# A change to a kernel

A Trainium2 kernel in raw Bass. Each change is traced through the code before it is run; then its result is given, and at the end why.

## The inputs

From the reference program:

~~~python
kernel_name = 'mk_rec_standalone_d1_rec_r8_6c65bb'
~~~

The reference program's inputs, by name, type and shape:

~~~text
r_dense_x: float32 [512, 13]
r_cat_idx: int32 [512, 26]
L0_rec_emb_table: float32 [26, 12500, 128]
L0_rec_Wd1: float32 [13, 512]
L0_rec_bd1: float32 [512]
L0_rec_Wd2: float32 [512, 256]
L0_rec_bd2: float32 [256]
L0_rec_Wdf: float32 [256, 128]
L0_rec_bdf: float32 [128]
L0_rec_Wt1: float32 [479, 1024]
L0_rec_bt1: float32 [1024]
L0_rec_Wt2: float32 [1024, 1024]
L0_rec_bt2: float32 [1024]
L0_rec_Wt3: float32 [1024, 512]
L0_rec_bt3: float32 [512]
L0_rec_Wt4: float32 [512, 256]
L0_rec_bt4: float32 [256]
L0_rec_Wo: float32 [256, 1]
L0_rec_bo: float32 [1]
~~~

## The kernel

This version passes the check below.

~~~python
import concourse.bass as bass
from concourse import mybir
from contextlib import ExitStack
F32 = mybir.dt.float32
F32R = mybir.dt.float32r
I32 = mybir.dt.int32
U32 = mybir.dt.uint32
ALU = mybir.AluOpType
ACT = mybir.ActivationFunctionType
P = 128
N_CAT, N_CONT, E, VOCAB = 26, 13, 128, 12500
BATCH = 512
TILES = BATCH // P
BOT = [N_CONT, 512, 256, E]
NZ = N_CAT + 1
HALF = NZ // 2
PAIRS = NZ * HALF
PAIR_CHUNKS = 3
IC = NZ // PAIR_CHUNKS
PC = IC * HALF
TOP = [PAIRS + E, 1024, 1024, 512, 256]
M1, M2, M3 = (n // P for n in TOP[1:4])
HALF2 = TOP[2] // 2
Q = 4
GROUPS = P // Q
SQ = 32
SETS = 4
SET = P // SETS
BF = P // SET
SET_BLOCKS = 6
BLOCKS = N_CAT
SET_COLUMNS = TILES * SETS * SET_BLOCKS
GROUP_BLOCKS = [4, 3, 4, 2] * 2
NG = len(GROUP_BLOCKS)
GROUP_FROM = [sum(GROUP_BLOCKS[:g]) for g in range(NG)]
ACT_ZT, DVE_ZT = 8, 6
RING = 34
PRODUCTS_1, PRODUCTS_2, PRODUCTS_3 = 6 * PAIR_CHUNKS, 6 * M1, 3 * M2
FEATURES_1 = [{6: [0]}] * 3 + [{}]
FEATURES_2 = [{3: [1], 18: [2], 28: [3], 46: [4]}] * 3 + [{}]
FEATURES_3 = [{1: [5], 8: [6], 12: [7]}] * 2 + [{4: [5], 14: [6]}, {}]
GRAMS_2 = [{10: 0, 34: 1}] * 3 + [{}]
GRAMS_3 = [{5: 2, 15: 3}] * 2 + [{10: 2}, {}]
LATE = TILES - 2
LAYER_4_IN_1 = 4
FIRST_COLUMNS = 2 * SET_BLOCKS
TURN_1, TURN_1B = PRODUCTS_1 - 5, 4
TURN_2 = PRODUCTS_2 // 2 + 6
TURN_2B = 6
TURNS = 5
LAST_TURN = 7
LOADS = [("w2", 0), ("w2", 1), ("w2", 2), ("w1", 0), ("w1", 1), ("w1", 2)] + [("w2", k) for k in range(3, M1)] + [("w3", k) for k in range(0, M2, 2)]
LOADS_12 = PAIR_CHUNKS + M1
IN_FLIGHT = 4
WHOLE_SPLITS = LOADS_12 - 1
SPLITS = [(name, k, 0, TOP[1]) for name, k in LOADS[:WHOLE_SPLITS]]
SPLITS += [("w2", M1 - 1, h * 512, 512) for h in range(2)]
SPLITS += [("w3", k, 0, 512) for k in range(6)]
SPLITS += [("w3", 6, 0, 1024)]
SPLITS_1 = 1 + SPLITS.index(("w1", 2, 0, TOP[1]))
SPLITS_H0, SPLITS_H1 = WHOLE_SPLITS + 5, WHOLE_SPLITS + 8
def split_of_w2(k):
    return max(n for n, s in enumerate(SPLITS) if s[0:2] == ("w2", k))
COLS = {}
_at = 0
for _name, _n in (("bd1", 4), ("bd2", 2), ("bdf", 1), ("bo", 1)):
    COLS[_name] = _at
    _at += _n
N_SMALL = _at
ROW2, ROW3, ROW4, ROWO = 0, TOP[2], TOP[2] + TOP[3], TOP[2] + TOP[3] + TOP[4]
N_ROWS = ROWO + TOP[4]
ROW1 = N_ROWS
def block_column(t, i):
    u, i = divmod(BLOCKS * t + i, BLOCKS // 2)
    if i == SET_BLOCKS:
        return SET_COLUMNS + u
    return 2 * SET_BLOCKS * u + (i if i < SET_BLOCKS else i - 1)
def group_of(i):
    return max(g for g in range(NG) if GROUP_FROM[g] <= i)
def at_least(engine, sem, n):
    if n > 0:
        engine.wait_ge(sem, n)
def build(nc, x_t, cat_idx, emb, small, rows_in, wd1, wd2, wdf, wt1, wt2, wt3, wt4, out):
    ctx = ExitStack()
    with ctx:
        def sb(name, shape, dt=F32, where=ctx):
            return where.enter_context(nc.sbuf_tensor(name, shape, dt))
        def pb(name, shape, dt=F32):
            return ctx.enter_context(nc.psum_tensor(name, shape, dt))
        def sem(name):
            return ctx.enter_context(nc.semaphore(name))
        w1h = sb("w1h", [P, PAIR_CHUNKS, TOP[1]], F32R)
        w2h = sb("w2h", [P, M1, TOP[2]], F32R)
        w3h = sb("w3h", [P, M2, TOP[3]], F32R)
        with ExitStack() as whole:
            w1 = sb("w1", [P, PAIR_CHUNKS, TOP[1]], where=whole)
            w2 = sb("w2", [P, M1, TOP[2]], where=whole)
            w3 = sb("w3", [P, M2, TOP[3]], where=whole)
        w1l = sb("w1l", [P, PAIR_CHUNKS, TOP[1]], F32R)
        w2l = sb("w2l", [P, M1, TOP[2]], F32R)
        w3l = sb("w3l", [P, M2, TOP[3]], F32R)
        w4 = sb("w4", [P, M3, TOP[4]])
        sm = sb("sm", [P, N_SMALL])
        bc = sb("bc", [P, N_ROWS])
        rows = sb("rows", [P, RING, E])
        zt = sb("zt", [P, GROUPS // 2, Q, 32])
        xb = sb("xb", [P, NZ + HALF, SQ])
        xp = sb("xp", [P, NZ, HALF])
        raw = sb("raw", [P, 2, HALF2])
        xth = sb("xth", [P, PAIR_CHUNKS, P], F32R)
        xtl = sb("xtl", [P, PAIR_CHUNKS, P], F32R)
        dense_t = sb("dense_t", [P, BATCH])
        pre = sb("pre", [P, TILES, TOP[1]])
        ident = sb("ident", [P, P])
        row_of = sb("row_of", [P, TILES * BLOCKS], I32)
        a3 = sb("a3", [P, M3, P])
        z4 = sb("z4", [P, 2, TOP[4]])
        logits = sb("logits", [P, P])
        probs = sb("probs", [TILES, P])
        table_warm = sb("table_warm", [P, 1])
        with ExitStack() as start:
            w1d = sb("w1d", [P, TOP[1]], where=start)
            bt1 = sb("bt1", [P, TOP[1]], where=start)
            xc = sb("xc", [N_CONT, BATCH], where=start)
            wd2_sb = sb("wd2_sb", [P, 4, BOT[2]], where=start)
            wdf_sb = sb("wdf_sb", [P, 2, BOT[3]], where=start)
            idx = sb("idx", [P, TILES * BLOCKS], I32, where=start)
            idx_clip = sb("idx_clip", [P, TILES * BLOCKS], I32, where=start)
            idx_neg = sb("idx_neg", [P, TILES * BLOCKS], I32, where=start)
            base = sb("base", [P, TILES * BLOCKS], I32, where=start)
            step = sb("step", [P, SET_COLUMNS], I32, where=start)
            quarter = sb("quarter", [P, 1], where=start)
        a1h = sb("a1h", [P, M1, P], F32R)
        a1l = sb("a1l", [P, M1, P], F32R)
        a2h = sb("a2h", [P, M2, P], F32R)
        a2l = sb("a2l", [P, M2, P], F32R)
        wd1_sb = a3[:].rearrange("p a b -> p (a b)")[0:N_CONT, :]
        flat_pre = pre[:].rearrange("p t n -> p (t n)")
        h1 = flat_pre[:, 0:4 * BATCH].rearrange("p (m b) -> p m b", m=4)
        h2 = flat_pre[:, 4 * BATCH:6 * BATCH].rearrange("p (m b) -> p m b", m=2)
        tp = pb("tp", [P, 2, 512])
        gp = pb("gp", [P, 4, 512])
        mp = pb("mp", [P, 2, 512])
        idx_in = sem("idx_in")
        bottom_in = sem("bottom_in")
        small_in = sem("small_in")
        wd2_in = sem("wd2_in")
        w1d_in = sem("w1d_in")
        bt1_in = sem("bt1_in")
        w4_in = sem("w4_in")
        rows_sem = sem("rows_sem")
        w_mid = sem("w_mid")
        w_in = [sem(f"w_in{n}") for n in range(len(LOADS))]
        step_made = sem("step_made")
        base_made = sem("base_made")
        ident_made = sem("ident_made")
        zeroed = sem("zeroed")
        idx_step = sem("idx_step")
        gathered = [[sem(f"gathered{p}_{g}") for g in range(NG)] for p in range(2)]
        bot_ready = sem("bot_ready")
        bot_out = sem("bot_out")
        pre_ready = sem("pre_ready")
        pre_out = sem("pre_out")
        w_hi = sem("w_hi")
        w_lo = sem("w_lo")
        ft_ready = sem("ft_ready")
        zt_act = sem("zt_act")
        zt_dve = sem("zt_dve")
        gram_ready = sem("gram_ready")
        xb_ready = sem("xb_ready")
        xp_act = sem("xp_act")
        xp_dve = sem("xp_dve")
        pairs_ready = sem("pairs_ready")
        xt_hi = sem("xt_hi")
        xt_lo = sem("xt_lo")
        l1_ready = sem("l1_ready")
        a1_hi = sem("a1_hi")
        a1_lo = sem("a1_lo")
        l2_ready = sem("l2_ready")
        a2_hi = sem("a2_hi")
        a2_lo = sem("a2_lo")
        l3_ready = sem("l3_ready")
        raw_ready = sem("raw_ready")
        turned = sem("turned")
        a3_ready = sem("a3_ready")
        l4_ready = sem("l4_ready")
        z4_ready = sem("z4_ready")
        logits_ready = sem("logits_ready")
        logits_turned = sem("logits_turned")
        probs_ready = sem("probs_ready")
        out_done = sem("out_done")
        def bias(name, m):
            return sm[:, COLS[name] + m:COLS[name] + m + 1]
        def grams_by_column(n):
            return gp[:, 0:2, :].rearrange("p k (g j) -> p j (k g)", j=SQ)[:, 0:n, :]
        def pairs_of(i0, n):
            flat = xb[:].rearrange("p a b -> p (a b)")
            return bass.AP(tensor=flat.tensor, offset=flat.offset + (SQ + 1) * i0 + SQ, ap=[list(flat.ap[0]), [SQ + 1, n], [SQ, HALF]])
        def zt_features(j, f0, f1):
            return zt[:].rearrange("p g q f -> p (g q) f")[:, SET * (j % 2):SET * (j % 2 + 1), f0:f1]
        def transposed(g, n0, nf):
            return gp[:, 2 + g % 2, n0 * SET:(n0 + nf) * SET].rearrange("p (f r) -> p r f", f=nf)
        def split_weights(n):
            name, k, c, size = SPLITS[n]
            if name == "w1":
                return [w[0:PC, k, :] for w in (w1, w1h, w1l)]
            if name == "w2":
                return [w[:, k, c:c + size] for w in (w2, w2h, w2l)]
            return [w[:, k:k + size // 512, :].rearrange("p k n -> p (k n)") for w in (w3, w3h, w3l)]
        def split_bank(n):
            if n >= WHOLE_SPLITS:
                return mp[:, 1 if n < SPLITS_H0 else 0, :]
            rows_of = PC if SPLITS[n][0] == "w1" else P
            return tp[:].rearrange("p k n -> p (k n)")[0:rows_of, :]
        def load_of(n):
            name, k = SPLITS[n][0:2]
            return LOADS.index((name, k - k % 2 if name == "w3" else k))
        block = ctx.enter_context(nc.Block())
        @block.sync
        def _(sp):
            sp.dma_start(idx[:], cat_idx).then_inc(idx_in, 16)
            sp.dma_start(wd1_sb[:], wd1).then_inc(bottom_in, 16)
            sp.dma_start(xc[:], x_t).then_inc(bottom_in, 16)
            sp.dma_start(sm[:], small).then_inc(small_in, 16)
            sp.dma_start(wd2_sb[:].rearrange("p k n -> p (k n)"), wd2).then_inc(wd2_in, 16)
            sp.wait_ge(idx_step, 4)
            sp.dma_start(wdf_sb[:].rearrange("p k n -> p (k n)"), wdf).then_inc(wd2_in, 16)
            def load_to_split(n):
                name, k = LOADS[n]
                if name == "w1":
                    dst, src = w1[0:PC, k, :], wt1[k * PC:(k + 1) * PC, :]
                elif name == "w2":
                    dst, src = w2[:, k, :], wt2[k * P:(k + 1) * P, :]
                else:
                    dst, src = w3[:, k:k + 2, :].rearrange("p k n -> p (k n)"), wt3[:, k // 2, :]
                sp.dma_start(dst, src).then_inc(w_in[n], 16)
            load_to_split(0)
            sp.dma_start(w1d[:], wt1[PAIRS:PAIRS + E, :]).then_inc(w1d_in, 16)
            load_to_split(1)
            sp.dma_start(bt1[:], bass.AP(tensor=rows_in.tensor, offset=rows_in.offset + ROW1, ap=[[0, P], [1, TOP[1]]])).then_inc(bt1_in, 16)
            for n in range(2, LOADS_12):
                if n >= IN_FLIGHT:
                    sp.wait_ge(w_in[n - IN_FLIGHT], 16)
                load_to_split(n)
            sp.wait_ge(gathered[0][NG - 1], 16 * GROUP_BLOCKS[NG - 1])
            for n in range(LOADS_12, LOADS_12 + 2):
                load_to_split(n)
            sp.wait_ge(w_in[LOADS_12], 16)
            sp.dma_start(bc[:], bass.AP(tensor=rows_in.tensor, offset=rows_in.offset, ap=[[0, P], [1, N_ROWS]])).then_inc(rows_sem, 16)
            for n in range(LOADS_12 + 2, len(LOADS)):
                sp.wait_ge(w_in[n - 1], 16)
                load_to_split(n)
            sp.wait_ge(rows_sem, 16)
            sp.wait_ge(w_in[len(LOADS) - 1], 16)
            sp.dma_start(w4[:].rearrange("p k n -> p (k n)"), wt4).then_inc(w4_in, 16)
            sp.wait_ge(probs_ready, 1)
            sp.dma_start(out.rearrange("(t p) c -> t (p c)", p=P), probs[:]).then_inc(out_done, 16)
            sp.wait_ge(out_done, 16)
        @block.gpsimd
        def _(pool):
            pool.iota(step[:], pattern=[[0, SETS * TILES], [VOCAB, SET_BLOCKS]], base=0, channel_multiplier=0).then_inc(step_made, 1)
            pool.memset(ident[:], 0.0).then_inc(ident_made, 1)
            pool.wait_ge(ident_made, 1)
            pool.affine_select(out=ident[:], in_=ident[:], compare_op=ALU.not_equal, fill=1.0, base=0,
                               pattern=[[-1, P]], channel_multiplier=1).then_inc(ident_made, 1)
            pool.wait_ge(idx_step, 4)
            for t in range(TILES):
                for i in range(BLOCKS):
                    n = BLOCKS * t + i
                    if n >= RING:
                        before, was = divmod(n - RING, BLOCKS)
                        pool.wait_ge(ft_ready, NG * before + group_of(was) + 1)
                    if t == 0 and i == SET_BLOCKS:
                        pool.wait_ge(idx_step, 8)
                    c = block_column(t, i)
                    pool.indirect_dma_start(
                        out=rows[:, n % RING, :], out_offset=None, in_=emb.rearrange("c v e -> (c v) e"),
                        in_offset=bass.IndirectOffsetOnAxis(ap=row_of[:, c:c + 1].bitcast(U32), axis=0),
                    ).then_inc(gathered[t % 2][group_of(i)], 16)
        @block.tensor
        def _(pe):
            def bottom():
                pe.wait_ge(bottom_in, 32)
                n = 0
                for m in range(4):
                    at_least(pe, bot_out, n - 1)
                    pe.matmul(mp[:, n % 2, :], wd1_sb[:, m * P:(m + 1) * P], xc[:], start=True, stop=True).then_inc(bot_ready, 1)
                    n += 1
                pe.wait_ge(wd2_in, 32)
                for m in range(2):
                    at_least(pe, bot_out, n - 1)
                    for k in range(4):
                        if m == 0:
                            pe.wait_ge(bot_out, k + 1)
                        last = pe.matmul(mp[:, n % 2, :], wd2_sb[:, k, m * P:(m + 1) * P], h1[:, k, :], start=(k == 0), stop=(k == 3))
                    last.then_inc(bot_ready, 1)
                    n += 1
                for k in range(2):
                    pe.wait_ge(bot_out, 4 + k + 1)
                    last = pe.matmul(mp[:, n % 2, :], wdf_sb[:, k, :], h2[:, k, :], start=(k == 0), stop=(k == 1))
                last.then_inc(bot_ready, 1)
            def dense_products(n):
                t, h = divmod(n, 2)
                if n == 0:
                    pe.wait_ge(bot_out, 7)
                elif n >= 2:
                    pe.wait_ge(pre_out, n - 1)
                pe.matmul(mp[:, (n + 1) % 2, :], dense_t[:, t * P:(t + 1) * P], w1d[:, h * 512:(h + 1) * 512], start=True, stop=True).then_inc(pre_ready, 1)
            def transpose_features(t, g):
                i0, nb = GROUP_FROM[g], GROUP_BLOCKS[g]
                pe.wait_ge(gathered[t % 2][g], 16 * nb * (t // 2 + 1))
                if g == 2:
                    pe.wait_ge(zt_act, ACT_ZT * t + 1)
                elif g == 3:
                    pe.wait_ge(zt_dve, DVE_ZT * t + 2)
                elif g == 4:
                    pe.wait_ge(zt_act, ACT_ZT * t + 3)
                elif g == 5:
                    pe.wait_ge(zt_dve, DVE_ZT * t + 3)
                elif g == 6:
                    pe.wait_ge(zt_act, ACT_ZT * t + 5)
                elif g == 7:
                    pe.wait_ge(zt_dve, DVE_ZT * t + 5)
                for n in range(nb):
                    last = pe.transpose(gp[:, 2 + g % 2, n * P:(n + 1) * P], rows[:, (BLOCKS * t + i0 + n) % RING, :], ident[:])
                last.then_inc(ft_ready, 1)
            def grams(t, j):
                pe.wait_ge(zt_act, ACT_ZT * t + 2 * (j + 1))
                pe.wait_ge(zt_dve, DVE_ZT * t + (1, 3, 4, 6)[j])
                for g in range(GROUPS // SETS * j, GROUPS // SETS * (j + 1)):
                    for q in range(Q):
                        c = SQ * (g % 16)
                        last = pe.matmul(gp[SQ * q:SQ * (q + 1), g // 16, c:c + NZ], zt[:, g % 16, q, :], zt[:, g % 16, q, 0:NZ], start=True, stop=True)
                last.then_inc(gram_ready, 1)
            def transpose_pairs(t):
                for c in range(PAIR_CHUNKS):
                    if c == 0:
                        pe.wait_ge(xp_act, t + 1)
                        pe.wait_ge(xb_ready, 2 * (t + 1))
                    if c == 1:
                        pe.wait_ge(xp_dve, t + 1)
                    src = xp[:, IC * c:IC * (c + 1), :].rearrange("p i d -> p (i d)")
                    last = pe.transpose(gp[0:PC, 1, c * P:(c + 1) * P], src, ident[:])
                last.then_inc(pairs_ready, 1)
            def layer_1(t):
                for n in range(PRODUCTS_1):
                    for g in FEATURES_1[t].get(n, ()):
                        transpose_features(t + 1, g)
                    if n == 0:
                        if t == 0:
                            pe.wait_ge(w_lo, SPLITS_1)
                            pe.wait_ge(pre_out, 2 * TILES)
                        pe.wait_ge(xt_hi, t + 1)
                    if n == 2 * PAIR_CHUNKS:
                        pe.wait_ge(xt_lo, t + 1)
                    if n == LAYER_4_IN_1 and 0 < t <= LATE:
                        layer_4(t - 1)
                    if n == PRODUCTS_1 // 2:
                        at_least(pe, z4_ready, t)
                    if n == TURN_1:
                        if t == 0:
                            pe.wait_ge(w_lo, WHOLE_SPLITS)
                        turn(t, 0)
                    h, r = divmod(n, PRODUCTS_1 // 2)
                    c, part = (r // 2, r % 2) if r < 2 * PAIR_CHUNKS else (r - 2 * PAIR_CHUNKS, 2)
                    a, w = ((xth, w1h), (xth, w1l), (xtl, w1h))[part]
                    last = pe.matmul(mp[:, h, :], a[0:PC, c, :], w[0:PC, c, h * 512:(h + 1) * 512], start=(r == 0), stop=(r == PRODUCTS_1 // 2 - 1))
                    if r == PRODUCTS_1 // 2 - 1:
                        last.then_inc(l1_ready, 1)
            def turn(t, i):
                pe.wait_ge(raw_ready, TURNS * t + i + 1)
                for c in range(4):
                    last = pe.transpose(tp[:, i % 2, c * P:(c + 1) * P], raw[:, i % 2, c * P:(c + 1) * P], ident[:])
                last.then_inc(turned, 1)
            def layer_2(t):
                for n in range(PRODUCTS_2):
                    for g in FEATURES_2[t].get(n, ()):
                        transpose_features(t + 1, g)
                    if n in GRAMS_2[t]:
                        grams(t + 1, GRAMS_2[t][n])
                    if n == TURN_1B:
                        turn(t, 1)
                    if n == TURN_2:
                        turn(t, 2)
                    h, k, part = n // (3 * M1), n % (3 * M1) // 3, n % 3
                    if t == 0 and h == 0 and part == 0:
                        pe.wait_ge(w_lo, 1 + split_of_w2(k))
                    if t == 0 and n == PRODUCTS_2 // 2:
                        pe.wait_ge(w_lo, SPLITS_H0)
                    cols = slice(h * HALF2, (h + 1) * HALF2)
                    if h == 0 and k % 4 == 0 and part == 0:
                        pe.wait_ge(a1_hi, 2 * t + k // 4 + 1)
                    if h == 0 and k % 4 == 0 and part == 2:
                        pe.wait_ge(a1_lo, 2 * t + k // 4 + 1)
                    a, w = ((a1h, w2h), (a1h, w2l), (a1l, w2h))[part]
                    last = pe.matmul(mp[:, h, :], a[:, k, :], w[:, k, cols], start=(k == 0 and part == 0), stop=(k == M1 - 1 and part == 2))
                    if k == M1 - 1 and part == 2:
                        last.then_inc(l2_ready, 1)
            def layer_3(t):
                if t == 0:
                    pe.wait_ge(w_lo, SPLITS_H1)
                for n in range(PRODUCTS_3):
                    if t == 0 and n == 3 * SPLITS[-1][1]:
                        pe.wait_ge(w_lo, len(SPLITS))
                    for g in FEATURES_3[t].get(n, ()):
                        transpose_features(t + 1, g)
                    if n in GRAMS_3[t]:
                        grams(t + 1, GRAMS_3[t][n])
                    if n == TURN_2B:
                        turn(t, 3)
                    k, part = n // 3, n % 3
                    if k % 4 == 0 and part == 0:
                        pe.wait_ge(a2_hi, 2 * t + k // 4 + 1)
                    if k % 4 == 0 and part == 2:
                        pe.wait_ge(a2_lo, 2 * t + k // 4 + 1)
                    a, w = ((a2h, w3h), (a2h, w3l), (a2l, w3h))[part]
                    last = pe.matmul(mp[:, 0, :], a[:, k, :], w[:, k, :], start=(n == 0), stop=(n == PRODUCTS_3 - 1))
                last.then_inc(l3_ready, 1)
            def last_layer_3(t):
                for half in range(2):
                    for h in range(2):
                        for n in range(PRODUCTS_3 // 2):
                            if half == 0 and h == 1 and n == 0:
                                turn(t, 3)
                            if half == 1 and h == 1 and n == LAST_TURN:
                                last_turn(t, 0)
                            k, part = 4 * half + n // 3, n % 3
                            if h == 0 and n == 0:
                                pe.wait_ge(a2_hi, 2 * t + half + 1)
                            if h == 0 and n == 2:
                                pe.wait_ge(a2_lo, 2 * t + half + 1)
                            a, w = ((a2h, w3h), (a2h, w3l), (a2l, w3h))[part]
                            last = pe.matmul(gp[:, 2 + h, 0:TOP[3] // 2], a[:, k, :], w[:, k, h * 2 * P:(h + 1) * 2 * P],
                                             start=(half == 0 and n == 0), stop=(half == 1 and n == PRODUCTS_3 // 2 - 1))
                        if half == 1:
                            last.then_inc(l3_ready, 1)
            def last_turn(t, h):
                pe.wait_ge(raw_ready, TURNS * t + 4 + h + 1)
                for c in range(2):
                    last = pe.transpose(tp[:, h, c * P:(c + 1) * P], raw[:, 0, (2 * h + c) * P:(2 * h + c + 1) * P], ident[:])
                last.then_inc(turned, 1)
            def layer_4(t):
                if t == 0:
                    pe.wait_ge(w4_in, 16)
                for k in range(M3):
                    if t < TILES - 1 and k == 0:
                        pe.wait_ge(a3_ready, t + 1)
                    if t == TILES - 1 and k == 2:
                        last_turn(t, 1)
                    if t == TILES - 1 and k % 2 == 0:
                        pe.wait_ge(a3_ready, t + 1 + k // 2)
                    last = pe.matmul(mp[:, 1, 0:TOP[4]], a3[:, k, :], w4[:, k, :], start=(k == 0), stop=(k == M3 - 1))
                last.then_inc(l4_ready, 1)
            def keep_warm(n):
                pe.matmul(mp[:, 1, 0:n], ident[:], w1d[:, 0:n], start=True, stop=True)
            bottom()
            pe.wait_ge(ident_made, 2)
            transpose_features(0, 0)
            transpose_features(0, 1)
            pe.wait_ge(w1d_in, 16)
            for m in range(2):
                dense_products(m)
            transpose_features(0, 2)
            grams(0, 0)
            transpose_features(0, 3)
            dense_products(2)
            grams(0, 1)
            transpose_features(0, 4)
            for m in range(3, 5):
                dense_products(m)
            transpose_features(0, 5)
            dense_products(5)
            grams(0, 2)
            dense_products(6)
            pe.wait_ge(pre_out, 7)
            keep_warm(512)
            keep_warm(512)
            transpose_features(0, 6)
            keep_warm(512)
            transpose_features(0, 7)
            keep_warm(256)
            grams(0, 3)
            dense_products(7)
            keep_warm(512)
            transpose_pairs(0)
            keep_warm(256)
            for t in range(LATE):
                layer_1(t)
                layer_2(t)
                layer_3(t)
                transpose_pairs(t + 1)
                turn(t, 4)
            t = LATE
            layer_1(t)
            layer_2(t)
            layer_3(t)
            transpose_features(t + 1, 7)
            turn(t, 4)
            grams(t + 1, 3)
            layer_4(t)
            transpose_pairs(t + 1)
            t = TILES - 1
            layer_1(t)
            layer_2(t)
            last_layer_3(t)
            layer_4(t)
            pe.wait_ge(logits_ready, TILES)
            pe.transpose(mp[:, 0, 0:P], logits[:], ident[:]).then_inc(logits_turned, 1)
        @block.scalar
        def _(sc):
            def split_hi(n):
                weights, high, _ = split_weights(n)
                sc.wait_ge(w_in[load_of(n)], 16)
                if n == len(SPLITS) - 1:
                    sc.wait_ge(w_in[len(LOADS) - 1], 16)
                sc.copy(high, weights).then_inc(w_hi, 1)
                if n < SPLITS_H1:
                    at_least(sc, w_lo, n)
                    if n == WHOLE_SPLITS:
                        sc.wait_ge(raw_ready, 2)
                    if n == SPLITS_H0:
                        sc.wait_ge(raw_ready, 3)
                    sc.copy(split_bank(n).bitcast(F32R), weights).then_inc(w_mid, 1)
            def bottom_out(n):
                name, m, dst = (("bd1", n, h1[:, n, :]) if n < 4 else ("bd2", n - 4, h2[:, n - 4, :]) if n < 6 else ("bdf", 0, dense_t[:]))
                sc.wait_ge(bot_ready, n + 1)
                sc.activation(dst, mp[:, n % 2, :], ACT.Relu, bias=bias(name, m)).then_inc(bot_out, 1)
            def features(t, g):
                j = g // 2
                sc.wait_ge(ft_ready, NG * t + g + 1)
                at_least(sc, gram_ready, SETS * t + j - 1)
                sc.copy(zt_features(j, 0, 16), transposed(g, 0, 16)).then_inc(zt_act, 1)
                if t == 0 and g == 0:
                    sc.wait_ge(bot_out, 7)
                n = GROUPS // SETS
                sc.copy(zt[:, n * (j % 2):n * (j % 2 + 1), :, N_CAT].rearrange("p g q -> p q g"),
                        dense_t[:, t * P:(t + 1) * P].rearrange("p (q g) -> p q g", q=Q)[:, :, n * j:n * (j + 1)]).then_inc(zt_act, 1)
            def pairs_out(t):
                sc.wait_ge(xb_ready, 2 * t + 1)
                sc.copy(xp[:, 0:NZ - HALF, :], pairs_of(0, NZ - HALF)).then_inc(xp_act, 1)
                sc.wait_ge(pairs_ready, t + 1)
                sc.copy(xth[0:PC, :, :].rearrange("p c b -> p (c b)"), gp[0:PC, 1, 0:PAIR_CHUNKS * P]).then_inc(xt_hi, 1)
            def layer_1_hi(t, h):
                sc.wait_ge(turned, TURNS * t + h + 1)
                sc.activation(a1h[:, 4 * h:4 * h + 4, :].rearrange("p m b -> p (m b)"), tp[:, h, :], ACT.Relu).then_inc(a1_hi, 1)
            def layer_2_hi(t, h):
                sc.wait_ge(turned, TURNS * t + 2 + h + 1)
                sc.activation(a2h[:, 4 * h:4 * h + 4, :].rearrange("p m b -> p (m b)"), tp[:, h, :], ACT.Relu).then_inc(a2_hi, 1)
            def relu_3(t):
                sc.wait_ge(turned, TURNS * t + 5)
                sc.activation(a3[:].rearrange("p m b -> p (m b)"), tp[:, 0, :], ACT.Relu).then_inc(a3_ready, 1)
            def sigmoid():
                sc.wait_ge(logits_turned, 1)
                sc.activation(probs[:], mp[0:TILES, 0, 0:P], ACT.Sigmoid, bias=sm[0:TILES, COLS["bo"]:COLS["bo"] + 1]).then_inc(probs_ready, 1)
            sc.wait_ge(ident_made, 2)
            sc.activation(table_warm[:], ident[:, 0:1], ACT.Sigmoid)
            sc.wait_ge(small_in, 16)
            for n in range(4):
                bottom_out(n)
            split_hi(0)
            split_hi(1)
            bottom_out(4)
            split_hi(2)
            bottom_out(5)
            bottom_out(6)
            sc.wait_ge(zeroed, 2)
            features(0, 0)
            split_hi(3)
            features(0, 2)
            split_hi(4)
            split_hi(5)
            features(0, 4)
            split_hi(6)
            split_hi(7)
            split_hi(8)
            features(0, 6)
            split_hi(9)
            pairs_out(0)
            for t in range(TILES - 1):
                for n in range(PRODUCTS_1):
                    for g in FEATURES_1[t].get(n, ()):
                        if g % 2 == 0:
                            features(t + 1, g)
                layer_1_hi(t, 0)
                for n in range(PRODUCTS_2):
                    if n == TURN_1B:
                        layer_1_hi(t, 1)
                        if t == 0:
                            for k in range(WHOLE_SPLITS, SPLITS_H0 - 2):
                                split_hi(k)
                    for g in FEATURES_2[t].get(n, ()):
                        if g % 2 == 0:
                            features(t + 1, g)
                    if n == PRODUCTS_2 // 2 - 1 and t == 0:
                        for k in range(SPLITS_H0 - 2, SPLITS_H0 + 1):
                            split_hi(k)
                    if n == TURN_2:
                        layer_2_hi(t, 0)
                        if t == 0:
                            for k in range(SPLITS_H0 + 1, len(SPLITS)):
                                split_hi(k)
                for n in range(PRODUCTS_3):
                    for g in FEATURES_3[t].get(n, ()):
                        if g % 2 == 0:
                            features(t + 1, g)
                    if n == TURN_2B:
                        layer_2_hi(t, 1)
                if t < LATE:
                    pairs_out(t + 1)
                    relu_3(t)
                else:
                    relu_3(t)
                    pairs_out(t + 1)
            t = TILES - 1
            layer_1_hi(t, 0)
            layer_1_hi(t, 1)
            layer_2_hi(t, 0)
            layer_2_hi(t, 1)
            for h in range(2):
                sc.wait_ge(turned, TURNS * t + 4 + h + 1)
                sc.activation(a3[:, 2 * h:2 * h + 2, :].rearrange("p m b -> p (m b)"), tp[:, h, 0:2 * P], ACT.Relu).then_inc(a3_ready, 1)
            sigmoid()
        @block.vector
        def _(ve):
            for k in range(BF):
                ve.memset(quarter[SET * k:SET * (k + 1), :], float(k * VOCAB)).then_inc(base_made, 1)
                ve.memset(base[SET * k:SET * (k + 1), SET_COLUMNS:], (BF * SET_BLOCKS + k % 2) * VOCAB).then_inc(base_made, 1)
            ve.wait_ge(step_made, 1)
            ve.wait_ge(base_made, 2 * BF)
            ve.tensor_scalar(base[:, 0:SET_COLUMNS], step[:], float(BF), quarter[:], ALU.mult, ALU.add).then_inc(base_made, 1)
            ve.wait_ge(idx_in, 16)
            ve.wait_ge(base_made, 2 * BF + 1)
            for n, cols in enumerate((slice(0, FIRST_COLUMNS), slice(FIRST_COLUMNS, TILES * BLOCKS))):
                ve.tensor_scalar(idx_clip[:, cols], idx[:, cols], float(-VOCAB), float(VOCAB - 1), ALU.max, ALU.min).then_inc(idx_step, 1)
                ve.wait_ge(idx_step, 4 * n + 1)
                ve.tensor_scalar(idx_neg[:, cols], idx_clip[:, cols], 0.0, float(VOCAB), ALU.is_lt, ALU.mult).then_inc(idx_step, 1)
                ve.tensor_tensor(idx[:, cols], idx_clip[:, cols], base[:, cols], ALU.add).then_inc(idx_step, 1)
                ve.wait_ge(idx_step, 4 * n + 3)
                ve.tensor_tensor(row_of[:, cols], idx[:, cols], idx_neg[:, cols], ALU.add).then_inc(idx_step, 1)
            ve.memset(zt[:, :, :, NZ:SQ], 0.0).then_inc(zeroed, 1)
            ve.memset(logits[:], 0.0).then_inc(zeroed, 1)
            def split_lo(n):
                weights, high, low = split_weights(n)
                if n < SPLITS_H1:
                    ve.wait_ge(w_mid, n + 1)
                    ve.tensor_tensor(low, weights, split_bank(n), ALU.subtract).then_inc(w_lo, 1)
                else:
                    ve.wait_ge(w_hi, n + 1)
                    ve.tensor_tensor(low, weights, high.bitcast(F32), ALU.subtract).then_inc(w_lo, 1)
            def dense_products_out(n):
                t, h = divmod(n, 2)
                if n == 0:
                    ve.wait_ge(bt1_in, 16)
                ve.wait_ge(pre_ready, n + 1)
                ve.tensor_tensor(pre[:, t, h * 512:(h + 1) * 512], mp[:, (n + 1) % 2, :], bt1[:, h * 512:(h + 1) * 512], ALU.add).then_inc(pre_out, 1)
            def features(t, g):
                j = g // 2
                ve.wait_ge(ft_ready, NG * t + g + 1)
                if g % 4 == 1:
                    at_least(ve, gram_ready, SETS * t + j - 1)
                    ve.tensor_copy(zt_features(j, 16, N_CAT), transposed(g, 0, 10)).then_inc(zt_dve, 1)
                    at_least(ve, gram_ready, SETS * t + j)
                    ve.tensor_copy(zt_features(j + 1, 24, N_CAT), transposed(g, 10, 2)).then_inc(zt_dve, 1)
                else:
                    at_least(ve, gram_ready, SETS * t + j - 1)
                    ve.tensor_copy(zt_features(j, 16, 24), transposed(g, 0, 8)).then_inc(zt_dve, 1)
            def turn_sums(t):
                ve.wait_ge(gram_ready, SETS * (t + 1))
                for x, n in ((xb[:, 0:NZ, :], NZ), (xb[:, NZ:NZ + HALF, :], HALF)):
                    ve.transpose(x, grams_by_column(n)).then_inc(xb_ready, 1)
                ve.wait_ge(xb_ready, 2 * (t + 1))
                ve.tensor_copy(xp[:, NZ - HALF:NZ, :], pairs_of(NZ - HALF, HALF)).then_inc(xp_dve, 1)
            def pairs_lo(t):
                ve.wait_ge(xt_hi, t + 1)
                ve.tensor_tensor(xtl[0:PC, :, :].rearrange("p c b -> p (c b)"), gp[0:PC, 1, 0:PAIR_CHUNKS * P],
                                 xth[0:PC, :, :].rearrange("p c b -> p (c b)").bitcast(F32), ALU.subtract).then_inc(xt_lo, 1)
            def layer_1_sum(t, h):
                ve.wait_ge(l1_ready, 2 * t + h + 1)
                ve.tensor_tensor(raw[:, h, :], mp[:, h, :], pre[:, t, h * 512:(h + 1) * 512], ALU.add).then_inc(raw_ready, 1)
            def layer_1_lo(t, h):
                ve.wait_ge(a1_hi, 2 * t + h + 1)
                ve.scalar_tensor_tensor(out=a1l[:, 4 * h:4 * h + 4, :].rearrange("p m b -> p (m b)"), in0=tp[:, h, :], scalar=0.0,
                                        in1=a1h[:, 4 * h:4 * h + 4, :].rearrange("p m b -> p (m b)").bitcast(F32),
                                        op0=ALU.max, op1=ALU.subtract).then_inc(a1_lo, 1)
            def layer_2_sum(t, h):
                ve.wait_ge(l2_ready, 2 * t + h + 1)
                ve.tensor_tensor(raw[:, h, :], mp[:, h, :], bc[:, ROW2 + h * HALF2:ROW2 + (h + 1) * HALF2], ALU.add).then_inc(raw_ready, 1)
            def layer_2_lo(t, h):
                ve.wait_ge(a2_hi, 2 * t + h + 1)
                ve.scalar_tensor_tensor(out=a2l[:, 4 * h:4 * h + 4, :].rearrange("p m b -> p (m b)"), in0=tp[:, h, :], scalar=0.0,
                                        in1=a2h[:, 4 * h:4 * h + 4, :].rearrange("p m b -> p (m b)").bitcast(F32),
                                        op0=ALU.max, op1=ALU.subtract).then_inc(a2_lo, 1)
            def layer_3_sum(t):
                ve.wait_ge(l3_ready, t + 1)
                ve.tensor_tensor(raw[:, 0, :], mp[:, 0, :], bc[:, ROW3:ROW3 + TOP[3]], ALU.add).then_inc(raw_ready, 1)
            def last_layers(t):
                ve.wait_ge(l4_ready, t + 1)
                ve.tensor_tensor(z4[:, 0, :], mp[:, 1, 0:TOP[4]], bc[:, ROW4:ROW4 + TOP[4]], ALU.add).then_inc(z4_ready, 1)
                ve.wait_ge(z4_ready, t + 1)
                ve.scalar_tensor_tensor(out=z4[:, 1, :], in0=z4[:, 0, :], scalar=0.0, in1=bc[:, ROWO:ROWO + TOP[4]], op0=ALU.max,
                                        op1=ALU.mult, accum_out=logits[:, t:t + 1]).then_inc(logits_ready, 1)
            for n in range(3):
                split_lo(n)
            features(0, 1)
            dense_products_out(0)
            dense_products_out(1)
            features(0, 3)
            split_lo(3)
            dense_products_out(2)
            split_lo(4)
            dense_products_out(3)
            dense_products_out(4)
            features(0, 5)
            split_lo(5)
            dense_products_out(5)
            split_lo(6)
            dense_products_out(6)
            split_lo(7)
            split_lo(8)
            features(0, 7)
            turn_sums(0)
            dense_products_out(7)
            pairs_lo(0)
            split_lo(9)
            for t in range(TILES - 1):
                for n in range(PRODUCTS_1):
                    for g in FEATURES_1[t].get(n, ()):
                        if g % 2:
                            features(t + 1, g)
                    if n == PRODUCTS_1 // 2:
                        layer_1_sum(t, 0)
                layer_1_lo(t, 0)
                layer_1_sum(t, 1)
                for n in range(PRODUCTS_2):
                    if n == TURN_1B:
                        layer_1_lo(t, 1)
                        if t == 0:
                            for k in range(WHOLE_SPLITS, SPLITS_H0):
                                split_lo(k)
                            ve.wait_ge(rows_sem, 16)
                    if n == PRODUCTS_2 // 2:
                        layer_2_sum(t, 0)
                    for g in FEATURES_2[t].get(n, ()):
                        if g % 2:
                            features(t + 1, g)
                    if n == TURN_2:
                        if t == 0:
                            split_lo(SPLITS_H0)
                        layer_2_lo(t, 0)
                        if t == 0:
                            for k in range(SPLITS_H0 + 1, len(SPLITS)):
                                split_lo(k)
                layer_2_sum(t, 1)
                for n in range(PRODUCTS_3):
                    for g in FEATURES_3[t].get(n, ()):
                        if g % 2:
                            features(t + 1, g)
                    if n == TURN_2B:
                        layer_2_lo(t, 1)
                if t < LATE:
                    turn_sums(t + 1)
                    layer_3_sum(t)
                    pairs_lo(t + 1)
                    last_layers(t)
                else:
                    layer_3_sum(t)
                    features(t + 1, 7)
                    turn_sums(t + 1)
                    last_layers(t)
                    pairs_lo(t + 1)
            t = TILES - 1
            layer_1_sum(t, 0)
            layer_1_lo(t, 0)
            layer_1_sum(t, 1)
            layer_1_lo(t, 1)
            for h in range(2):
                layer_2_sum(t, h)
                layer_2_lo(t, h)
            for h in range(2):
                ve.wait_ge(l3_ready, t + h + 1)
                ve.tensor_tensor(raw[:, 0, 2 * h * P:2 * (h + 1) * P], gp[:, 2 + h, 0:TOP[3] // 2],
                                 bc[:, ROW3 + 2 * h * P:ROW3 + 2 * (h + 1) * P], ALU.add).then_inc(raw_ready, 1)
            last_layers(t)
def pair_rows():
    rows = []
    for i in range(NZ):
        for d in range(1, HALF + 1):
            lo, hi = sorted((i, (i + d) % NZ))
            rows.append(lo * (2 * NZ - lo - 1) // 2 + hi - lo - 1)
    return rows
def by_partition(w):
    return w.reshape(-1, P, w.shape[1]).transpose(1, 0, 2).reshape(P, -1)
def kernel(**inputs):
    import numpy as np
    import concourse.bacc as bacc
    from concourse.bass_utils import run_bass_kernel_spmd as run
    a = {k.replace("L0_rec_", ""): np.asarray(v) for k, v in inputs.items()}
    small = np.concatenate([np.broadcast_to(a[n], (P, 1)) if n == "bo" else a[n].reshape(-1, P).T for n in COLS], axis=1)
    order = pair_rows() + list(range(PAIRS, PAIRS + E))
    by_set = a["r_cat_idx"].reshape(TILES, Q, SETS, GROUPS // SETS, N_CAT).transpose(0, 2, 3, 1, 4).reshape(TILES, SETS, SET, N_CAT)
    blocks = by_set[..., :BF * SET_BLOCKS].reshape(TILES, SETS, SET, SET_BLOCKS, BF).transpose(4, 2, 0, 1, 3).reshape(P, -1)
    shared = by_set[..., BF * SET_BLOCKS:].reshape(2 * TILES, 2, SET, 2).transpose(1, 3, 2, 0).reshape(P, -1)
    laid_out = {
        "x_t": a["r_dense_x"].T, "cat_idx": np.concatenate([blocks, shared], axis=1), "emb": a["emb_table"], "small": small,
        "rows": np.concatenate([a[n].reshape(1, -1) for n in ("bt2", "bt3", "bt4", "Wo", "bt1")], axis=1), "wd1": a["Wd1"], "wd2": by_partition(a["Wd2"]), "wdf": by_partition(a["Wdf"]),
        "wt1": a["Wt1"][order], "wt2": a["Wt2"], "wt3": by_partition(a["Wt3"]).reshape(P, M2 // 2, -1), "wt4": by_partition(a["Wt4"]),
    }
    nc = bacc.Bacc("TRN2", target_bir_lowering=False, num_devices=1, dynamic_dma_scratch_size=8192)
    arrays, args = {}, []
    for name, x in laid_out.items():
        x = np.ascontiguousarray(x)
        arrays[f"in_{name}"] = x
        args.append(nc.dram_tensor(f"in_{name}", x.shape, mybir.dt.from_np(x.dtype), kind="ExternalInput").ap())
    args.append(nc.dram_tensor("out_0", (BATCH, 1), F32, kind="ExternalOutput").ap())
    build(nc, *args)
    r = run(nc, [arrays], core_ids=[0])
    return r.results[0]["out_0"]
~~~

## The check

Each version is built for the chip and then run in the instruction-level simulator with its race detector on. The run must end, and the outputs must be finite and agree with the reference within bounds. A version can fail by a data race, a semaphore race, a deadlock, NaN or inf, wrong values, a read of memory that it has not written, or a refusal by the build. The simulator fills memory that was never written with NaN and refuses most reads of bytes that still belong to an earlier tile. The race detector takes semaphore waits and drains, with what follows from them, as order. Queue order serves between TensorE's matmuls and transposes, except in the row-tile case below; on another engine it does not order a compute instruction's write after an earlier compute instruction's read, whatever the distance. It also counts as data races, when nothing orders them, two engines on one PSUM bank and 32-partition quadrant, reads included; two matmuls from different row tiles of one tiling mode into one bank and quadrant; and two Pool instructions in which different Q7 cores both read or both write the same 16 partitions, the cores being counted from each operand's start partition. A wait on an engine's compute instruction covers its earlier compute instructions. Most reads of SBUF or PSUM bytes last written under another tensor's name are refused, padding included.

## Change 1, to the kernel above

~~~diff
--- before.py
+++ after.py
@@ -350,9 +350,13 @@
                         if t == 0:
                             pe.wait_ge(w_lo, SPLITS_1)
                             pe.wait_ge(pre_out, 2 * TILES)
+                        if 0 < t <= LATE:
+                            pe.wait_ge(raw_ready, TURNS * t)
                         pe.wait_ge(xt_hi, t + 1)
                     if n == 2 * PAIR_CHUNKS:
                         pe.wait_ge(xt_lo, t + 1)
+                    if n == 2 and 0 < t <= LATE:
+                        turn(t - 1, 4)
                     if n == LAYER_4_IN_1 and 0 < t <= LATE:
                         layer_4(t - 1)
                     if n == PRODUCTS_1 // 2:
@@ -489,7 +493,6 @@
                 layer_2(t)
                 layer_3(t)
                 transpose_pairs(t + 1)
-                turn(t, 4)
             t = LATE
             layer_1(t)
             layer_2(t)
~~~

### Trace

1. The hunks in order.
 - Hunk 1a: in `layer_1(t)` at n == 0, for t = 1 and 2, adds `pe.wait_ge(raw_ready, TURNS * t)`. It touches `raw_ready` and guards `mp[:, 0]`.
 - Hunk 1b: at n == 2, for t = 1 and 2, adds `turn(t - 1, 4)`. It touches `raw[:, 0]`, `tp[:, 0]`, `ident`, `raw_ready` and `turned`.
 - Hunk 2: removes `turn(t, 4)` from the end of the `range(LATE)` body.

2. Are the turns neither lost nor doubled? LATE = TILES - 2 = 2. The removed calls were turn(0,4) and turn(1,4). The added calls are turn(0,4) in layer_1(1) and turn(1,4) in layer_1(2). layer_1(0) and layer_1(3) fail `0 < t <= LATE`, and turn(2,4) stays after `transpose_features(t + 1, 7)`. On `turned`, turn(0,4) is the fifth increment, and turn(1,0) at n = TURN_1 = 18 - 5 = 13 is the sixth. The consumers `TURNS * t + 5` and `TURNS * t + h + 1` keep their meaning.

3. The n == 0 wait. Layer 3 of tile t-1 leaves its sum in `mp[:, 0, :]`, and `layer_3_sum` reads it. Could layer_1(t)'s first matmul with `start=True` overwrite bank 0 under that read? Per tile `raw_ready` rises twice for layer 1, twice for layer 2 and once for layer 3, so 5t is exactly the completion of layer_3_sum(t-1): 5 for t = 1, 10 for t = 2. The removed turn carried that same wait before layer_1. The new wait precedes the first product, and no feature transpose falls at n = 0 (`FEATURES_1` uses 6). `pe.wait_ge(raw_ready, TURNS * t)` closes it.

4. Does that wait deadlock? On the vector queue, tile 0 ends with turn_sums(1), layer_3_sum(0), pairs_lo(1), last_layers(0). turn_sums(1) needs `gram_ready` 8. grams(1,3) is issued at product 15 of layer_3(0), before the wait. layer_3_sum(0) needs `l3_ready` 1, also earlier. For t = 2 the same queue gives `gram_ready` 12 and `l3_ready` 2, both from the t = 1 trip. No cycle.

5. The scalar queue runs `pairs_out(t + 1)` and then `relu_3(t)` for t < LATE. With the turn now late, pairs_out(1) needs `xb_ready` 3 and `pairs_ready` 2, and transpose_pairs(1) comes before layer_1(1). Its `transpose_pairs` waits are `xp_act` 2, from pairs_out's first copy, `xb_ready` 4 and `xp_dve` 2, from turn_sums(1); none needs the moved turn. Then `xt_hi` 2 releases n = 0, n = 2 runs turn(0,4), relu_3(0) sees `turned` 5, and layer_4(0) at n = 4 gets `a3_ready` 1. pairs_lo(1) needs only `xt_hi` and serves `xt_lo` at n = 6. Features(2,0) on the scalar queue follows relu_3(0), which is already released when its transposes are issued at n = 6. last_layers(0) gets `l4_ready` 1, and `z4_ready` 1 serves n = 9. The chain moves forward.

6. Is `tp[:, 0]` free when turn(t-1,4) writes it? Its previous content is turn(t-1,2), read by layer_2_hi(t-1,0) and layer_2_lo(t-1,0). layer_3(t-1) waited on `a2_hi` and `a2_lo` at 2(t-1)+1. Both reads are done.

7. Is relu_3(t-1)'s read finished before the next write of that bank? The next writer is turn(t,0) at n = 13. layer_4(t-1) at n = 4 waits on `a3_ready` t, the completion of relu_3(t-1), on the same queue earlier. Between n = 2 and n = 4 PE writes only `mp` bank 0. Closed.

8. `raw[:, 0]` is read by the moved transposes and next written by layer_1_sum(t,0), behind `l1_ready` 2t+1. That increment sits on product n = 8. The Trainium skill's TensorE page says matmuls start and complete in program order, so this increment covers the transposes at n = 2. No race remains.

9. Do the transposes break the open accumulation in `mp[:, 0]`? The PSUM page of the Trainium skill says clearing is confined to the bank holding the output. `tp` and `mp` are separate bank-sized allocations, so the bits of `mp` bank 0 stay set.

10. layer_4(t-1) writes `mp[:, 1]`, last read by layer_2_sum(t-1,1). turn(t-1,3) waited on its increment 5(t-1)+4, and the n == 0 wait covers it again. relu_3 writes `a3`; its former reader layer_4(t-2) ran a tile earlier on PE, before the increment of `turned` that releases relu_3. Operands of the moved turn are unchanged in shape and legality.

11. The riskiest new access is layer_1's bank 0 write against layer_3_sum, closed by `pe.wait_ge(raw_ready, TURNS * t)`; the late read of `raw[:, 0]` is closed by the `l1_ready` increment at n = 8. No suspicion remains open, so the forecast is that the version passes.

Verdict before the run: it passes the check (chance of passing: 96 in 100).

### Result

The version passed the check. It also gave the right result on a Trainium2 chip.

## Why change 1 passed

A near version failed with a data race:

~~~text
PsumBankConflict: PSUM bank conflict (core 0): PE WRITE(mp) and the earlier DVE READ(mp) both use PSUM bank 6, partitions 0-31, and nothing orders them: the earlier instruction is DVE instruction #74 and engine PE is only synchronized with DVE instructions through #73.
Prior Instruction I-2194 : DVE TensorTensor wait:S[l3_ready]>=1 out=[dt.float32@raw_set:[[1024, 128], [1, 512]]] in=[dt.float32@mp_set:[[1024, 128], [1, 512]], dt.float32@bc_set+1024:[[2048, 128], [1, 512]]] op=AluOpType.add  update:S[raw_ready]++1
[cut]
~~~

From that version to this one:

~~~diff
--- before.py
+++ after.py
@@ -351,4 +351,6 @@
                             pe.wait_ge(w_lo, SPLITS_1)
                             pe.wait_ge(pre_out, 2 * TILES)
+                        if 0 < t <= LATE:
+                            pe.wait_ge(raw_ready, TURNS * t)
                         pe.wait_ge(xt_hi, t + 1)
                     if n == 2 * PAIR_CHUNKS:
~~~

The place that could break is product n == 0 of `layer_1(t)`, whose `start=True` matmul overwrites `mp[:, 0, :]` while `layer_3_sum(t - 1)` may still read layer 3's sum there. Before the change the wait inside `turn(t, 4)`, on `raw_ready` at 5t + 5, stood ahead of the next `layer_1` and ordered this. Moving the turn to n == 2 takes that wait behind two products. The added `pe.wait_ge(raw_ready, TURNS * t)` puts the order back: the fifth `raw_ready` increment of a tile is `layer_3_sum`.

The near version lacks only that wait and its `if`. Its message names a PE write of `mp`, bank 6, against DVE instruction #74, a TensorTensor that waits on `l3_ready>=1`, reads `mp` and increments `raw_ready`: `layer_3_sum(0)`. PE was synchronized only through #73. `xt_hi` does not cover #74, since the scalar copy behind it needs only `transpose_pairs` and `turn_sums`, which precedes `layer_3_sum` on the vector queue. The rule, that two engines on one PSUM bank and quadrant need an order, is stated by the PSUM page and by the message.

The moved transposes read `raw[:, 0, :]` safely, as `layer_1_sum(t, 0)` waits on `l1_ready` from n == 8.

The trace in hindsight. The forecast was right. Step 3 decided it: it found the layer 3 read of bank 0 and counted 5 and 10 as the `raw_ready` values that cover it; the near version's message confirms this hazard. The result settles the doubts on deadlock (steps 4 and 5), on `tp[:, 0]` (steps 6 and 7) and on the open accumulation (step 9), where the chip run agreed too.

To carry over. When a block that contains a semaphore wait is moved later on the TensorE queue, check which PSUM writes it now trails and whether another wait orders them after the other engine's last read of that bank.
